# GNN kernel: bf16 split of the node table shared between ScalarE and VectorE, prologue reordering and scratch moves, one more selected tile per iteration, and an output finished in two pieces

A Trainium2 kernel in raw Bass, reviewed for correctness before it was run.

## The reference

~~~python
import numpy as np
import jax
import jax.numpy as jnp
def _softmax(x, axis=-1):
    return jax.nn.softmax(x, axis=axis)
def _gelu(x):
    return jax.nn.gelu(x, approximate=True)
def _silu(x):
    return jax.nn.silu(x)
def _sigmoid(x):
    return jax.nn.sigmoid(x)
def _layernorm(x, axis=-1, eps=1e-05):
    m = jnp.mean(x, axis=axis, keepdims=True)
    v = jnp.var(x, axis=axis, keepdims=True)
    return (x - m) / jnp.sqrt(v + eps)
def _scatter_add(tgt, idx, src, axis=0):
    return tgt.at[idx].add(src)
def _segment_sum(src, seg, n):
    return jax.ops.segment_sum(src, seg, n)
kernel_name = 'mk_gnn_preln_d1_gnn_r8_5e6148'
def setup_inputs(seed: int=0):
    np.random.seed(seed)
    _w = jnp.asarray
    def _rec_inputs():
        import jax
        import jax.numpy as jnp
        _gk = jax.random.key(seed)
        x = -0.0005121 + 1.001 * jax.random.normal(jax.random.fold_in(_gk, 1), (12500, 32), jnp.float32)
        src = jax.random.randint(jax.random.fold_in(_gk, 2), (400000,), 0, 12500, jnp.int32)
        dst = jax.random.randint(jax.random.fold_in(_gk, 3), (400000,), 0, 12500, jnp.int32)
        _o = jnp.argsort(dst, stable=True)
        src = src[_o]
        dst = dst[_o]
        edge_attr_16 = 0.00012405 + 0.99998 * jax.random.normal(jax.random.fold_in(_gk, 11), (400000, 16), jnp.float32)
        edge_type_8 = jax.random.randint(jax.random.fold_in(_gk, 13), (400000,), 0, 8, jnp.int32)
        node_type_4 = jax.random.randint(jax.random.fold_in(_gk, 14), (12500,), 0, 4, jnp.int32)
        return (x, src, dst, edge_attr_16, edge_type_8, node_type_4)
    x, src, dst, edge_attr_16, edge_type_8, node_type_4 = _rec_inputs()
    def _L0_gnn_setup():
        import jax, jax.numpy as jnp
        import numpy as np
        N = 12500
        E = 200000
        IN = 32
        OUT = 32
        NT = 4
        ET = 8
        ETE = 16
        ED = 16
        EAE = 16
        SLOPE = 0.2
        def _lrelu(v):
            return jnp.where(v >= 0, v, SLOPE * v)
        key = jax.random.key(seed)
        ks = jax.random.split(key, 10)
        x = jax.random.normal(ks[0], (N, IN), jnp.float32)
        edge_index = jax.random.randint(ks[1], (2, E), 0, N)
        node_type = jax.random.randint(ks[2], (N,), 0, NT)
        edge_type = jax.random.randint(ks[3], (E,), 0, ET)
        edge_attr = jax.random.normal(ks[4], (E, ED), jnp.float32)
        s = 1.0 / np.sqrt(IN)
        hetero_w = jax.random.uniform(ks[5], (NT, IN, OUT), jnp.float32, -s, s)
        hetero_b = jnp.zeros((NT, OUT), jnp.float32)
        edge_type_emb = jax.random.normal(ks[6], (ET, ETE), jnp.float32)
        edge_attr_w = jax.random.normal(ks[7], (ED, EAE), jnp.float32) / np.sqrt(ED)
        att_w = jax.random.normal(ks[8], (2 * OUT + ETE + EAE, 1), jnp.float32) * 0.1
        lin_w = jax.random.normal(ks[9], (OUT + EAE, OUT), jnp.float32) / np.sqrt(OUT + EAE)
        return dict(x=x, edge_attr=edge_attr, hetero_w=hetero_w, hetero_b=hetero_b, edge_type_emb=edge_type_emb, edge_attr_w=edge_attr_w, att_w=att_w, lin_w=lin_w, edge_index=edge_index, node_type=node_type, edge_type=edge_type)
    _L0_gnn_all = _L0_gnn_setup()
    _L0_gnn_in = {k: v for k, v in _L0_gnn_all.items() if k in ('hetero_w', 'hetero_b', 'edge_type_emb', 'edge_attr_w', 'att_w', 'lin_w')}
    del _L0_gnn_all
    return {'x': x, 'src': src, 'dst': dst, 'edge_attr_16': edge_attr_16, 'edge_type_8': edge_type_8, 'node_type_4': node_type_4, 'L0_gnn_hetero_w': _L0_gnn_in['hetero_w'], 'L0_gnn_hetero_b': _L0_gnn_in['hetero_b'], 'L0_gnn_edge_type_emb': _L0_gnn_in['edge_type_emb'], 'L0_gnn_edge_attr_w': _L0_gnn_in['edge_attr_w'], 'L0_gnn_att_w': _L0_gnn_in['att_w'], 'L0_gnn_lin_w': _L0_gnn_in['lin_w']}
def reference(x, src, dst, edge_attr_16, edge_type_8, node_type_4, L0_gnn_hetero_w, L0_gnn_hetero_b, L0_gnn_edge_type_emb, L0_gnn_edge_attr_w, L0_gnn_att_w, L0_gnn_lin_w):
    import jax
    import jax.numpy as jnp
    def _L0_gnn_ref(x, edge_attr, hetero_w, hetero_b, edge_type_emb, edge_attr_w, att_w, lin_w, edge_index, node_type, edge_type):
        import jax, jax.numpy as jnp
        import numpy as np
        N = 12500
        E = 200000
        IN = 32
        OUT = 32
        NT = 4
        ET = 8
        ETE = 16
        ED = 16
        EAE = 16
        SLOPE = 0.2
        def _lrelu(v):
            return jnp.where(v >= 0, v, SLOPE * v)
        xl = jnp.einsum('ni,nio->no', x, hetero_w[node_type]) + hetero_b[node_type]
        src, dst = (edge_index[0], edge_index[1])
        ete = _lrelu(edge_type_emb[edge_type])
        eae = _lrelu(edge_attr @ edge_attr_w)
        x_i = xl[dst]
        x_j = xl[src]
        alpha = _lrelu(jnp.concatenate([x_i, x_j, ete, eae], axis=-1) @ att_w)
        amax = jax.ops.segment_max(alpha, dst, num_segments=N)
        alpha = jnp.exp(alpha - amax[dst])
        denom = jax.ops.segment_sum(alpha, dst, num_segments=N)
        alpha = alpha / (denom[dst] + 1e-16)
        msg = jnp.concatenate([x_j, eae], axis=-1) @ lin_w * alpha
        out = jax.ops.segment_sum(msg, dst, num_segments=N)
        return out
    edge_index = jnp.stack([src, dst])
    h = jnp.maximum(_layernorm(x, axis=-1), 0.0)
    x = x + _L0_gnn_ref(h, edge_attr_16, L0_gnn_hetero_w, L0_gnn_hetero_b, L0_gnn_edge_type_emb, L0_gnn_edge_attr_w, L0_gnn_att_w, L0_gnn_lin_w, edge_index, node_type_4, edge_type_8)
    return x
_drawn_inputs = setup_inputs
def setup_inputs(seed=0):
    import zlib
    import numpy as np
    out = dict(_drawn_inputs(seed))
    spreads = {'L0_gnn_hetero_b': (0.0, 0.1)}
    factors = {'L0_gnn_edge_type_emb': 4.747}
    for name, (base, spread) in spreads.items():
        noise = np.random.default_rng([zlib.crc32(name.encode()), seed]).standard_normal(out[name].shape)
        drawn = base * np.exp(spread * noise) if base else spread * noise
        out[name] = jnp.asarray(drawn.astype(out[name].dtype))
    for name, factor in factors.items():
        out[name] = (out[name] * factor).astype(out[name].dtype)
    return out
~~~

## The kernel before

This version passed the check below.

Parts that the change does not touch are left out, as marked.

~~~python
import concourse.bass as bass
from concourse import mybir
from contextlib import ExitStack
N_NODES = 12500
N_EDGES = 400000
F_IN = 32
F_EDGE = 16
N_NODE_TYPES = 4
N_EDGE_TYPES = 8
SLOPE = 0.2
P = 128
EPP = N_EDGES // P
NPP = -(-N_NODES // P)
N_PAD = P * NPP
T = 25
CHUNKS = EPP // T
U = 5
ITERS = CHUNKS // U
TS = (4, 3, 4, 3, 3)
TS_BEFORE = (0, 4, 7, 11, 14)
TS_ITER = sum(TS)
TSM = max(TS)
SEL = CHUNKS * TSM
G = 5
TG = T // G
YW = F_IN + 2
NG = 7
GN = NPP // NG
VW = F_IN + 1
RW = F_IN + 3
META = 3 * T + 1
BIG = 3.0e38
ROUND = 12582912.0
N7 = 7
NODE_ITERS = NPP // N7
WARM_UP = 14
MB = N7 * N_NODE_TYPES
def gnn_kernel(nc, x, meta, dst_rows, dst_tmajor, sel_src, row_edges, row_last, edge_attr_t, node_type,
               hetero_wT, hetero_bT, edge_type_emb, edge_attr_w, att_w, lin_w, out):
    fp32, bf16, i32 = mybir.dt.float32, mybir.dt.bfloat16, mybir.dt.int32
    ALU, ACT, AX = mybir.AluOpType, mybir.ActivationFunctionType, mybir.AxisListType
    ds = bass.ds
    table_dram = nc.dram_tensor("table_dram", (N_PAD, YW), fp32, kind="Internal").ap()
    dst_hi_dram = nc.dram_tensor("dst_hi_dram", (CHUNKS, T * P), bf16, kind="Internal").ap()
    sel_code_dram = nc.dram_tensor("sel_code_dram", (CHUNKS, TSM * P), mybir.dt.float16, kind="Internal").ap()
    rows_dram = nc.dram_tensor("rows_dram", (N_EDGES + N_PAD, RW), fp32, kind="Internal").ap()
# ... lines 47 to 50 left out
    with ctx:
        def sb(name, shape, dt=fp32):
            return ctx.enter_context(nc.sbuf_tensor(name, shape, dt))
        def sem(name):
            return ctx.enter_context(nc.semaphore(name))
# ... lines 56 to 84 left out
        last_rows = node_buf[:].rearrange("p (n f) -> p n f", f=RW)
        def in_node_buf(at, shape, parts=P):
            size = shape[0] * shape[1]
            return node_buf[0:parts, at:at + size].rearrange("p (a b) -> p a b", b=shape[1])
# ... lines 89 to 130 left out
        sel_node = sb("sel_node", [P, SEL])
        code_sb = [dst_f[:, (NG + u) * (TSM * P // 2):(NG + u + 1) * (TSM * P // 2)].bitcast(mybir.dt.float16)
                   for u in range(U)]
        sel_onehot = dst_f[:, 0:NG * TSM * P // 2].bitcast(bf16).rearrange("p (g e) -> p g e", g=NG)
        sel_mask = sb("sel_mask", [P, TSM, GN])
        sel_prod = h[:].rearrange("p n f -> p (n f)")[:, T * NPP:T * NPP + VW * GN].rearrange("p (f n) -> p f n", n=GN)
        sel_tmp = [parts[:].rearrange("p k g m -> p (k g m)").bitcast(fp32)[:, k * 2 * SEL:(k + 1) * 2 * SEL] for k in range(4)]
        differ = sb("differ", [P, P], bf16)
        sign_sums = sb("sign_sums", [P, NPP])
        sign_parts = sb("sign_parts", [P, 3, NPP], bf16)
        cnt = sb("cnt", [P, NPP])
        pos = sb("pos", [P, NPP], i32)
        redge_i = sb("redge_i", [P, 4], i32)
# ... lines 144 to 165 left out
        def bank(name, n=1):
            return ctx.enter_context(nc.psum_tensor(name, [P, n, 512], fp32))
# ... lines 168 to 195 left out
        hm_ready = sem("hm_ready")
        hmT_mm = sem("hmT_mm")
        hmT_sb = sem("hmT_sb")
        tab_mm = sem("tab_mm")
        tab_sb = sem("tab_sb")
        table_out = sem("table_out")
        hi_ready = sem("hi_ready")
        hi_out = sem("hi_out")
        s_parts = sem("s_parts")
        sel_in = sem("sel_in")
        codes_ready = sem("codes_ready")
        codes_out = sem("codes_out")
        code_in = [sem(f"code_in{u}") for u in range(U)]
        sel_first_ready = sem("sel_first_ready")
        sel_onehot_ready = sem("sel_onehot_ready")
        parts_ready = sem("parts_ready")
        sel_mm = sem("sel_mm")
        sel_read = sem("sel_read")
        gather_turns = sem("gather_turns")
        meta_in = [sem(f"meta_in{u}") for u in range(U)]
        attr_in = [sem(f"attr_in{u}") for u in range(U)]
        hib_in = [sem(f"hib_in{u}") for u in range(U)]
# ... lines 218 to 259 left out
        merge_wT_mm = sem("merge_wT_mm")
        merge_wT_sb = sem("merge_wT_sb")
        merge_sum_mm = sem("merge_sum_mm")
        merge_row_ready = sem("merge_row_ready")
        merge_out = sem("merge_out")
        joined_out = sem("joined_out")
        last_in = sem("last_in")
        out_ready = sem("out_ready")
        out_done = sem("out_done")
        def count(n):
            return n + 1
        def selected(i, u):
            return i * TS_ITER + TS_BEFORE[u]
# ... lines 273 to 280 left out
        def _(sp):
# ... lines 282 to 287 left out
            def load_attr(c, u):
                sp.dma_start(attr_sb[u][:], edge_attr_t[:, ds(c, 1), :].rearrange("k a m -> k (a m)")).then_inc(
                    attr_in[u], 16)
            sp.dma_start(x_sb, x).then_inc(x_in, 16)
            sp.dma_start(ntype[:], node_type).then_inc(x_in, 16)
            for dst, src in ((scores_w[:, 0:F_IN], lin_w[0:F_IN, :]),
# ... lines 294 to 298 left out
                             (redge_i[:], row_edges), (rlast_i[:], row_last.partition_broadcast(P))):
                sp.dma_start(dst, src).then_inc(weights_in, 16)
            sp.dma_start(dst_i, dst_tmajor).then_inc(dst_in, 16)
            for u in range(U):
                sp.dma_start(meta_sb[u][:], meta[:, u, :]).then_inc(meta_in[u], 16)
            sp.wait_ge(zeroed, 2)
            for g in range(G):
# ... lines 306 to 308 left out
                sp.dma_start(msg_w[k, g * VW + F_IN:(g + 1) * VW],
                             att_w[2 * F_IN + F_EDGE:2 * F_IN + 2 * F_EDGE, :]).then_inc(diag_in, 16)
            for u in range(U):
                load_attr(u, u)
            sp.wait_ge(tab_sb, NODE_ITERS + 2)
            sp.dma_start(table_dram.rearrange("(p n) f -> p n f", p=P), table).then_inc(table_out, 16)
            sp.wait_ge(hi_ready, 1)
            sp.dma_start(dst_hi_dram.rearrange("c (a b) -> (c a b)", a=1).rearrange("(p e) -> p e", p=P),
                         hi_b).then_inc(hi_out, 16)
            sp.dma_start(sel_tmp[0].bitcast(i32), sel_src).then_inc(sel_in, 16)
            sp.dma_start(dst_i, dst_rows).then_inc(dst_in, 16)
            sp.wait_ge(hi_out, 16)
            for u in range(U):
                load_hib(u, u)
            sp.wait_ge(codes_ready, 1)
            sp.dma_start(sel_code_dram.rearrange("c (a b) -> (c a b)", a=1).rearrange("(p e) -> p e", p=P),
                         sel_code[:]).then_inc(codes_out, 16)
# ... lines 326 to 329 left out
            sp.wait_ge(node_rows_ready, 1)
            sp.dma_start(node_rows, tile_rows[:].unsqueeze(1).broadcast_to([P, NPP, RW])).then_inc(node_rows_out, 16)
            with sp.Fori(1, ITERS) as i:
                for u in range(U):
                    sp.wait_ge(sums_ready, count(i * U + u + 1 - U))
                    sp.dma_start(meta_sb[u][:], meta[:, ds(i * U + u, 1), :].rearrange("p a m -> p (a m)")).then_inc(
                        meta_in[u], 16)
                    load_hib(i * U + u, u)
# ... lines 338 to 342 left out
            sp.wait_ge(sel_mm, count(ITERS * TS_ITER))
            sp.dma_start(x_sb, x).then_inc(x_in, 16)
            with sp.If(flag < 1):
                sp.dma_start(tails[:], rows_pm[:, EPP - 1, :]).then_inc(tails_in, 16)
                sp.wait_ge(tails_in, 16)
            with sp.If(flag >= 1):
                sp.wait_ge(node_rows_out, 16)
                with sp.Fori(0, EPP) as t:
                    sp.dma_start(tile_rows[:], rows_pm[:, ds(t, 1), :].rearrange("p a f -> p (a f)")).then_inc(
                        tile_in, 16)
                    sp.dma_start(next_row[:], rows_after[:, ds(t, 1), VW:RW].rearrange("p a f -> p (a f)")).then_inc(tile_in, 16)
                    sp.wait_ge(merge_row_ready, t + 1)
                    sp.sem_inc(sp_turns, 1)
            sp.wait_ge(out_ready, 1)
            sp.dma_start(out, h[:]).then_inc(out_done, 16)
            sp.wait_ge(out_done, 16)
            sp.wait_ge(table_out, 16)
        @block.gpsimd
        def _(pool):
            nc.gpsimd.memset(attr_w[:], 0.0).then_inc(zeroed, 1)
            nc.gpsimd.memset(msg_w[:], 0.0).then_inc(zeroed, 1)
            nc.gpsimd.memset(ident[:], 0.0).then_inc(consts, 1)
# ... lines 365 to 374 left out
            with pool.Fori(0, ITERS) as i:
                for u in range(U):
                    pool.wait_ge(meta_in[u], (i + 1) * 16)
                    pool.sem_inc(gather_turns, 1)
                    for t in range(T - TS[u]):
                        nc.gpsimd.indirect_dma_start(
                            gath[u][:, t, :], None, table_dram,
                            bass.IndirectOffsetOnAxis(ap=meta_sb[u][:, t:t + 1], axis=0)).then_inc(gathered[u], 16)
            for u in range(U):
                pool.wait_ge(stored[u], 16 * ITERS + 1)
            flag = is_unsorted(pool)
            with pool.If(flag < 1):
                pool.wait_ge(head_idx_ready, 1)
                nc.gpsimd.indirect_dma_start(own[:], None, rows_dram,
                                             bass.IndirectOffsetOnAxis(ap=head_idx[:, 0:1], axis=0)).then_inc(own_in, 16)
                pool.wait_ge(joined_ready, 1)
                nc.gpsimd.indirect_dma_start(rows_dram, bass.IndirectOffsetOnAxis(ap=head_idx[:, 1:2], axis=0),
                                             joined[:], None, bounds_check=N_EDGES - 1, oob_is_err=False).then_inc(
                    joined_out, 16)
                pool.wait_ge(joined_out, 16)
            with pool.If(flag >= 1):
                pool.wait_ge(node_rows_out, 16)
                with pool.Fori(0, EPP) as t:
                    pool.wait_ge(merge_idx_ready, t + 1)
                    pool.sem_inc(gather_turns, 1)
                    nc.gpsimd.indirect_dma_start(
                        own[:], None, rows_dram,
                        bass.IndirectOffsetOnAxis(ap=merge_idx[:, 0:1], axis=0)).then_inc(node_in, 16)
                    pool.wait_ge(merge_row_ready, t + 1)
                    pool.sem_inc(gather_turns, 1)
# ... lines 405 to 408 left out
                    pool.sem_inc(gather_turns, 1)
            pool.wait_ge(pos_ready, 1)
            pool.wait_ge(node_rows_out, 16)
            for n in range(NPP):
                nc.gpsimd.indirect_dma_start(
                    last_rows[:, n, :], None, rows_dram,
                    bass.IndirectOffsetOnAxis(ap=pos[:, n:n + 1], axis=0)).then_inc(last_in, 16)
        @block.scalar
        def _(act):
            start_at_one(act, hmT_sb, rows_sums, *stored)
            act.wait_ge(node_w_mm, 1)
            nc.scalar.copy(node_w[:], ps_misc[:, 0, 0:YW])
            nc.scalar.copy(node_b[:], ps_misc[0:MB, 0, YW:2 * YW]).then_inc(node_w_sb, 1)
            act.wait_ge(var_ready, 1)
            nc.scalar.sqrt(stat[:, 3, :], stat[:, 2, :]).then_inc(dev_ready, 1)
            with act.Fori(0, NODE_ITERS // 2) as i:
                for k in range(2):
                    n = i * 2 + k
                    act.wait_ge(hmT_mm, n + 1)
                    act.wait_ge(tab_mm, n + 1)
                    for b, w in enumerate((4 * P, 3 * P)):
                        last = nc.scalar.copy(hmT[k][:, b * 4 * P:b * 4 * P + w], ps_hmT[k][:, b, 0:w])
                    last.then_inc(hmT_sb, 1)
            act.wait_ge(head_counted, 1)
            act.wait_ge(table_out, 16)
            act.wait_ge(parts_ready, 1)
            def scale_attr(c):
                act.wait_ge(attr_mm, c + 1)
                act.wait_ge(eae_ready, count(c))
                nc.scalar.mul(eae_s, ps_attr[0:G * F_EDGE, :, 0:TG * P // 2], SLOPE).then_inc(eae_scaled, 1)
            def chunk(i, u, final):
                c = i * U + u
                act.wait_ge(places_ready, c + 1)
                act.wait_ge(signs_mm, count(c))
                for t in range(T):
                    nc.scalar.activation(sign_hi[:, t, :], half128[:], ACT.Sign, bias=hic[u][:, t:t + 1],
                                         scale=-1.0)
                    last = nc.scalar.activation(sign_lo[:, t, :], half128[:, 0:NPP], ACT.Sign,
                                                bias=loc[u][:, t:t + 1], scale=-1.0)
                last.then_inc(signs_ready, 1)
                act.wait_ge(args_ready, c + 1)
                nc.scalar.activation(wts[:], args[:], ACT.Exp).then_inc(exp_done, 1)
                act.wait_ge(stored[u], i * 16 + 1)
                nc.scalar.copy(rows[u][:, :, VW], mrun[:, 1:T + 1])
                nc.scalar.copy(rows[u][:, :, VW + 1], dstc[u][:, 1:T + 1])
                act.wait_ge(exp_done, c + 1)
                act.wait_ge(sums_ready, count(c))
                nc.scalar.copy(keep[:, :, 1:T + 1], wts[:, 1:2, :].broadcast_to([P, VW, T])).then_inc(
                    keep_ready, 1)
                if not final:
                    scale_attr(c + 1)
                act.wait_ge(sums_ready, count(c + 1))
                nc.scalar.copy(rows[u][:, :, 0:VW], sums[:, :, 1:T + 1].rearrange("p f t -> p t f")).then_inc(
                    rows_sums, 1)
                act.wait_ge(rows_sums, count(c + 1))
                act.dma_start(rows_pm[:, ds(c * T, T), :], rows[u][:]).then_inc(stored[u], 16)
            scale_attr(0)
            with act.Fori(0, ITERS - 1) as i:
# ... lines 467 to 471 left out
            with act.If(flag < 1):
                act.wait_ge(targs_ready, 1)
                nc.scalar.activation(wtail[:], mtail[:], ACT.Exp)
                nc.scalar.activation(fix[:, 2:3], fix[:, 1:2], ACT.Exp).then_inc(texp_done, 1)
            with act.If(flag >= 1):
                with act.Fori(0, EPP) as t:
                    act.wait_ge(merge_args, t + 1)
                    nc.scalar.activation(wtail[:], mtail[:], ACT.Exp)
                    nc.scalar.activation(fix[:, 2:3], fix[:, 1:2], ACT.Exp).then_inc(merge_exp, 1)
        @block.tensor
        def _(pe):
# ... lines 483 to 492 left out
            def transposes(n, k):
# ... lines 494 to 498 left out
                for j in range(N7):
                    last = nc.tensor.transpose(ps_hmT[k][:, j // 4, j % 4 * P:(j % 4 + 1) * P], hm[k][:, j, :],
                                               ident[:])
                last.then_inc(hmT_mm, 1)
            def products(n, k):
                pe.wait_ge(hmT_sb, count(n + 1))
# ... lines 505 to 557 left out
            def chunk(i, u, final):
# ... lines 559 to 572 left out
                for g in range(TG):
                    last = nc.tensor.matmul(ps_msg[:, g // 3, g % 3 * G * VW:(g % 3 + 1) * G * VW],
                                            eae_flat[:, g * P:(g + 1) * P], msg_w[:], start=True, stop=True)
                last.then_inc(msg_mm, 1)
                dst_scores(c, 4)
                if not final:
# ... lines 579 to 582 left out
                for t in range(T):
                    last = nc.tensor.matmul(ps_signs, sign_hi[:, t, :], sign_lo[:, t, :], start=(t == 0),
                                            stop=(t == T - 1))
                last.then_inc(signs_mm, 1)
                if not final:
                    for j in range(3, TS[after[1]]):
                        select(*after, j)
            attr_product(0, 0)
            pe.wait_ge(parts_ready, 1)
            for j in range(TS[0]):
                select(0, 0, j)
# ... lines 594 to 599 left out
            for k in range(3):
                last = nc.tensor.matmul(ps_misc[:, 1, 0:NPP], differ[:], sign_parts[:, k, :], start=(k == 0),
                                        stop=(k == 2))
            last.then_inc(differ_mm, 1)
            flag = is_unsorted(pe)
            with pe.If(flag < 1):
# ... lines 606 to 624 left out
        def _(dve):
# ... lines 626 to 629 left out
            def done(ins, at=0):
                steps[0] += 1
                ins.then_inc(dve_step, 1)
                dve.wait_ge(dve_step, at + steps[0])
            def step(ins):
                steps[0] += 1
                ins.then_inc(dve_step, 1)
                return steps[0]
            def need(k, at):
                dve.wait_ge(dve_step, at + k)
            def stage(own_steps):
                taken = [0]
                def stage_done(ins, at=0):
                    taken[0] += 1
                    ins.then_inc(own_steps, 1)
                    dve.wait_ge(own_steps, at + taken[0])
                return stage_done
            v.memset(keep[:, :, 0:1], 0.0)
            v.memset(sums[:], 0.0).then_inc(zeros_ready, 1)
            v.memset(sign_sums[:], 0.0)
            v.memset(tile_rows[:, 0:VW], 0.0)
            v.memset(tile_rows[:, VW:VW + 1], -BIG)
            v.memset(tile_rows[:, VW + 1:RW], -1.0).then_inc(node_rows_ready, 1)
            v.memset(ps_signs, 0.0)
            done(v.memset(mrun[:], 0.0))
            dve.wait_ge(weights_in, 9 * 16)
            v.tensor_copy(het_bT7[:], het_bT[:].unsqueeze(1).broadcast_to([F_IN, N7, N_NODE_TYPES])).then_inc(
                node_b7_ready, 1)
            dve.wait_ge(x_in, 32)
# ... lines 659 to 678 left out
            v.tensor_tensor(node_b7[:], node_b[:].unsqueeze(1).broadcast_to([MB, N7, YW]),
                            group_sel[:].unsqueeze(2).broadcast_to([MB, N7, YW]), ALU.mult).then_inc(node_b7_ready, 1)
            def by_type(n, k):
                v.tensor_tensor(hm[k][:].rearrange("p n (k f) -> p n k f", f=F_IN),
# ... lines 683 to 691 left out
            def table_rows(n, k):
                dve.wait_ge(tab_mm, n + 3)
                v.tensor_scalar(table[:, ds(n * N7, N7), :],
                                ps_misc[:, k, 0:N7 * YW].rearrange("p (n f) -> p n f", f=YW), 1.0, None,
                                ALU.mult).then_inc(tab_sb, 1)
            by_type(0, 0)
            by_type(1, 1)
# ... lines 699 to 701 left out
                by_type(i * 2 + 2, 0)
                table_rows(i * 2, 0)
                by_type(i * 2 + 3, 1)
                table_rows(i * 2 + 1, 1)
            from_psum(NODE_ITERS - 2, 0)
            from_psum(NODE_ITERS - 1, 1)
            table_rows(NODE_ITERS - 2, 0)
            table_rows(NODE_ITERS - 1, 1)
            dve.wait_ge(tab_sb, NODE_ITERS + 2)
            score = table[:, :, F_IN + 1]
            done(v.tensor_copy(s_dst[:, 0, :], score))
            done(v.tensor_tensor(s_rest[:], score, s_dst[:, 0, :], ALU.subtract))
            done(v.tensor_copy(s_dst[:, 1, :], s_rest[:]))
            done(v.tensor_tensor(s_rest[:], s_rest[:], s_dst[:, 1, :], ALU.subtract))
            v.tensor_copy(s_dst[:, 2, :], s_rest[:]).then_inc(s_parts, 1)
            def div98(to, src, at=0):
                done(v.tensor_scalar(to, src, 1.0 / NPP, 0.5 / NPP - 0.5, ALU.mult, ALU.add), at)
                done(v.tensor_scalar(to, to, ROUND, ROUND, ALU.add, ALU.subtract), at)
            dve.wait_ge(dst_in, 16)
            done(v.tensor_copy(dst_f[:], dst_i))
            div98(hi_f[:], dst_f[:])
            v.tensor_copy(hi_b, hi_f[:]).then_inc(hi_ready, 1)
            dve.wait_ge(sel_in, 16)
            node, row, group = sel_tmp[1:4]
            done(v.tensor_copy(node, sel_tmp[0].bitcast(i32)))
            div98(row, node)
            done(v.scalar_tensor_tensor(node, row, -float(NPP), node, ALU.mult, ALU.add))
            done(v.tensor_scalar(group, node, 1.0 / GN, 0.5 / GN - 0.5, ALU.mult, ALU.add))
            done(v.tensor_scalar(group, group, ROUND, ROUND, ALU.add, ALU.subtract))
            v.scalar_tensor_tensor(sel_code[:], group[:, 0:SEL], float(P), row[:, 0:SEL], ALU.mult,
                                   ALU.add).then_inc(codes_ready, 1)
            done(v.scalar_tensor_tensor(sel_node[:], group[:, SEL:2 * SEL], -float(GN), node[:, SEL:2 * SEL], ALU.mult,
                                        ALU.add))
            done(v.scalar_tensor_tensor(emb_act[:], emb[:], SLOPE, emb[:], ALU.mult, ALU.max))
            done(v.tensor_tensor(emb_act[:], emb_act[:], att_type[:].unsqueeze(1).broadcast_to(
                [P, N_EDGE_TYPES, F_EDGE]), ALU.mult))
            done(v.tensor_reduce(type_score[:], emb_act[:], AX.X, ALU.add))
            v.tensor_scalar(half128[:], free128[:], 0.5, None, ALU.add)
            done(v.tensor_scalar(wtail[:], free128[:], part[:, 0:1], None, ALU.subtract))
            v.tensor_scalar(mtail[:], wtail[:], 1.0, None, ALU.is_equal)
            done(v.tensor_scalar(wtailT[:], wtail[:], -(P - 1.0), None, ALU.is_equal))
            done(v.tensor_tensor(mtail[:], wtailT[:], mtail[:], ALU.subtract))
            v.tensor_tensor(differ[:], ident[:], mtail[:], ALU.add)
            done(v.tensor_copy(redge[:], redge_i[:]))
            done(v.tensor_copy(rlast[:], rlast_i[:]))
            dve.wait_ge(dst_in, 32)
            done(v.tensor_copy(dst_f[:], dst_i))
            v.memset(before_me[:], 1.0)
            done(v.scalar_tensor_tensor(hi_f[:, 0:EPP - 1], dst_f[:, 0:EPP - 1], 1.0, dst_f[:, 1:EPP], ALU.mult,
                                        ALU.is_gt, accum_out=falls[:, 0:1]))
            done(v.tensor_tensor(falls[:, 1:2], redge[:, 2:3], redge[:, 0:1], ALU.is_gt))
            v.tensor_tensor(falls[:, 0:1], falls[:, 0:1], falls[:, 1:2], ALU.add).then_inc(falls_ready, 1)
            dve.wait_ge(falls_mm, 1)
            done(v.tensor_scalar(unsorted[:], ps_misc[:, 0, 0:1], 1.0, None, ALU.min))
            v.tensor_copy(unsorted_i[:], unsorted[:]).then_inc(unsorted_ready, 1)
            v.tensor_scalar(dst_f[:], dst_f[:], redge[:, 0:1], 0.0, ALU.is_equal, ALU.add,
                            accum_out=head[:, 0:1]).then_inc(head_counted, 1)
            dve.wait_ge(head_counted, 1)
            done(v.scalar_tensor_tensor(head[:, 1:2], part[:], float(EPP), head[:, 0:1], ALU.mult, ALU.add))
            done(v.tensor_scalar(head[:, 1:2], head[:, 1:2], -1.0, None, ALU.add))
            done(v.tensor_tensor(head[:, 2:3], redge[:, 0:1], redge[:, 2:3], ALU.is_equal))
            done(v.tensor_tensor(head[:, 3:4], redge[:, 1:2], redge[:, 3:4], ALU.is_equal))
            done(v.scalar_tensor_tensor(head[:, 3:4], head[:, 0:1], float(EPP), head[:, 3:4], ALU.is_equal, ALU.mult))
            done(v.scalar_tensor_tensor(head[:, 4:5], head[:, 3:4], 0.0, head[:, 2:3], ALU.is_equal, ALU.mult))
            done(v.tensor_scalar(head[:, 5:6], head[:, 4:5], -float(2 ** 21), float(2 ** 21), ALU.mult, ALU.add))
            done(v.tensor_tensor(head[:, 5:6], head[:, 5:6], head[:, 1:2], ALU.add))
            done(v.tensor_copy(head_idx[:, 0:1], head[:, 1:2]))
            done(v.tensor_copy(head_idx[:, 1:2], head[:, 5:6]))
            done(v.tensor_scalar(contrib[:], free128[:], part[:, 0:1], None, ALU.is_lt))
            done(v.scalar_tensor_tensor(contrib[:], rlast[:], redge[:, 0:1], contrib[:], ALU.is_equal, ALU.mult))
            rest = rows[0][:].rearrange("p a b -> p (a b)")[:, 0:VW * GN].rearrange("p (f n) -> p f n", n=GN)
            for g in range(NG):
                whole = table[:, g * GN:(g + 1) * GN, 0:VW].rearrange("p n f -> p f n")
                part_of = [parts[:, k, g, :].rearrange("p (f n) -> p f n", n=GN) for k in range(3)]
                done(v.tensor_copy(part_of[0], whole))
                done(v.tensor_tensor(rest, whole, part_of[0], ALU.subtract))
                done(v.tensor_copy(part_of[1], rest))
                done(v.tensor_tensor(rest, rest, part_of[1], ALU.subtract))
                last = v.tensor_copy(part_of[2], rest)
                if g < NG - 1:
                    done(last)
            last.then_inc(parts_ready, 1)
            dve.wait_ge(parts_ready, 1)
            def select_onehots(u, tiles, ready):
                for g in range(NG):
                    last = v.tensor_scalar(sel_onehot[:, g, tiles], code_sb[u][:, tiles], part_group[:, g:g + 1],
                                           None, ALU.is_equal)
                last.then_inc(ready, 1)
            def select_first(i, u):
                c = i * U + u
                dve.wait_ge(code_in[u], (i + 1) * 16)
                if not isinstance(c, int) or c:
                    dve.wait_ge(sel_mm, count(selected(i, u) - TS[u - 1] + 1))
                select_onehots(u, slice(0, P), sel_first_ready)
            def select_others(i, u):
# ... lines 797 to 801 left out
            def take_product(i, u, j):
                dve.wait_ge(sel_mm, count(selected(i, u) + j + 1))
                v.tensor_tensor(sel_prod, ps_sel[:, j % 2, 0:VW * GN].rearrange("p (f n) -> p f n", n=GN),
                                sel_mask[:, j:j + 1, :].broadcast_to([P, VW, GN]), ALU.mult).then_inc(sel_read, 1)
            def take_sum(i, u, j):
                dve.wait_ge(sel_read, count(selected(i, u) + j + 1))
                return step(v.tensor_reduce(gath[u][:, T - 1 - j, 0:VW], sel_prod, AX.X, ALU.add))
            def picks(c, u, g):
                dve.wait_ge(pick_mm, count(c * TG + g + 1))
                for j in range(G):
                    t = g * G + j
                    v.scalar_tensor_tensor(pick[:, t, :], free98[:], loc[u][:, t:t + 1],
                                           ps_pick[:, g % 2, j * NPP:(j + 1) * NPP], ALU.is_equal, ALU.mult,
                                           accum_out=dscore[:, t:t + 1]).then_inc(picked, 1)
            placed = [0]
            def place(n, i, u, at=0):
                if n == 0:
                    dve.wait_ge(meta_in[u], (i + 1) * 16)
                    placed[0] = step(v.tensor_copy(dstc[u][:], meta_sb[u][:, T:2 * T + 1]))
                    return
                need(placed[0], at)
                if n == 1:
                    placed[0] = step(v.tensor_scalar(hic[u][:], dstc[u][:, 1:T + 1], 1.0 / NPP, 0.5 / NPP - 0.5,
                                                     ALU.mult, ALU.add))
                elif n == 2:
                    placed[0] = step(v.tensor_scalar(hic[u][:], hic[u][:], ROUND, ROUND, ALU.add, ALU.subtract))
                else:
                    v.scalar_tensor_tensor(loc[u][:], hic[u][:], -float(NPP), dstc[u][:, 1:T + 1], ALU.mult,
                                           ALU.add).then_inc(places_ready, 1)
            def sum_signs(c):
                dve.wait_ge(signs_mm, count(c))
                dve.wait_ge(signs_summed, count(c))
                v.tensor_tensor(sign_sums[:], sign_sums[:], ps_signs, ALU.add).then_inc(signs_summed, 1)
            def dst_onehot(i, u):
                dve.wait_ge(hib_in[u], (i + 1) * 16)
                v.tensor_scalar(onehot[:], hib_sb[u][:], part[:, 0:1], None, ALU.is_equal).then_inc(
                    onehot_ready, 1)
            def chunk(i, u, at, final):
# ... lines 840 to 843 left out
                k_type = step(v.tensor_copy(etc[:], m[:, 2 * T + 1:3 * T + 1]))
                dve.wait_ge(places_ready, c + 1)
                picks(c, u, 0)
                need(k_type, at)
# ... lines 848 to 878 left out
                k_score = step(v.tensor_tensor(escore[:], escore[:], dscore[:], ALU.add))
                dve.wait_ge(gathered[u], (i + 1) * (16 * (T - TS[u])))
                dve.wait_ge(msg_mm, count(c + 1))
                v.tensor_tensor(msg[:, 0:3 * G, :], gath[u][:, 0:3 * G, 0:VW],
# ... lines 883 to 903 left out
                need(k, at)
                v.tensor_tensor(args[:, 1, :], args[:, 1, :], mrun[:, 1:T + 1], ALU.subtract).then_inc(
                    args_ready, 1)
                if not final:
# ... lines 908 to 928 left out
                if not final:
                    for j in range(3, TS[after[1]]):
                        need(k_take, at)
                        take_product(*after, j)
                        k_take = take_sum(*after, j)
            dve.wait_ge(table_out, 16)
            for n in range(4):
                place(n, 0, 0)
            select_first(0, 0)
            need(select_others(0, 0), 0)
            dst_onehot(0, 0)
            for j in range(TS[0]):
                take_product(0, 0, j)
                need(take_sum(0, 0, j), 0)
            select_first(0, 1)
            before = steps[0]
            STEPS = U * 16 + TS_ITER
# ... lines 946 to 967 left out
            done(v.scalar_tensor_tensor(cnt[:], scale[:, 0, :], unsorted[:, 0:1], cnt[:], ALU.mult, ALU.add))
            v.tensor_copy(pos[:], cnt[:]).then_inc(pos_ready, 1)
            flag = is_unsorted(dve)
            with dve.If(flag < 1):
                joined_step = stage(join_step)
                dve.wait_ge(tails_in, 16)
                v.tensor_copy(mtail[:], tails[:, VW:VW + 1].broadcast_to([P, P])).then_inc(head_idx_ready, 1)
                dve.wait_ge(mtail_mm, 1)
                joined_step(v.tensor_tensor(mtail[:], ps_misc[:, 0, 0:P], contrib[:], ALU.mult))
# ... lines 977 to 981 left out
                joined_step(v.tensor_tensor(fix[:, 1:2], own[:, VW:VW + 1], fix[:, 0:1], ALU.subtract))
                v.tensor_scalar(mtail[:], mtail[:], fix[:, 0:1], None, ALU.subtract).then_inc(targs_ready, 1)
                dve.wait_ge(wtailT_mm, 1)
                v.tensor_copy(wtailT[:], ps_misc[:, 0, P:2 * P]).then_inc(wtailT_sb, 1)
# ... lines 986 to 990 left out
            with dve.If(flag >= 1):
# ... lines 992 to 994 left out
                STEPS = 14
                with dve.Fori(0, EPP) as t:
# ... lines 997 to 1007 left out
                    v.tensor_copy(mtail[:], mg[:, 3:4].broadcast_to([P, P]))
                    v.tensor_copy(contrib[:], tile_rows[:, VW:VW + 1].broadcast_to([P, P])).then_inc(merge_keys, 1)
                    v.tensor_scalar(merge_idx[:, 0:1], tile_rows[:, VW + 1:RW], float(N_EDGES), None,
                                    ALU.add).then_inc(merge_idx_ready, 1)
# ... lines 1012 to 1025 left out
                    v.tensor_tensor(fix[:, 1:2], own[:, VW:VW + 1], fix[:, 0:1], ALU.subtract)
                    v.tensor_scalar(mtail[:], mtail[:], fix[:, 0:1], None, ALU.subtract).then_inc(merge_args, 1)
                    dve.wait_ge(merge_wT_mm, t + 1)
                    v.tensor_copy(wtailT[:], ps_misc[:, 1, 0:P]).then_inc(merge_wT_sb, 1)
                    v.tensor_copy(joined[:, VW:VW + 1], fix[:, 0:1])
                    v.tensor_copy(joined[:, VW + 1:RW], tile_rows[:, VW + 1:RW])
                    dve.wait_ge(merge_sum_mm, t + 1)
                    v.scalar_tensor_tensor(joined[:, 0:VW], own[:, 0:VW], fix[:, 2:3],
                                           ps_misc[:, 1, 2 * P:2 * P + VW], ALU.mult,
                                           ALU.add).then_inc(merge_row_ready, 1)
            finished = stage(last_step)
            dve.wait_ge(last_in, 16 * NPP)
            dve.wait_ge(x_in, 48)
            finished(v.tensor_tensor(scale[:, 0, :], last_rows[:, :, VW + 1], node_id[:, 0:NPP], ALU.is_equal))
            finished(v.tensor_scalar(scale[:, 1, :], last_rows[:, :, F_IN], 1e-16, None, ALU.add))
            finished(v.reciprocal(scale[:, 1, :], scale[:, 1, :]))
            finished(v.tensor_tensor(scale[:, 0, :], scale[:, 0, :], scale[:, 1, :], ALU.mult))
            finished(v.tensor_tensor(h[:], last_rows[:, :, 0:F_IN], scale[:, 0, :].unsqueeze(2).broadcast_to(
                [P, NPP, F_IN]), ALU.mult))
            v.tensor_tensor(h[:], h[:], x_sb, ALU.add).then_inc(out_ready, 1)
def kernel(x, src, dst, edge_attr_16, edge_type_8, node_type_4, L0_gnn_hetero_w, L0_gnn_hetero_b,
           L0_gnn_edge_type_emb, L0_gnn_edge_attr_w, L0_gnn_att_w, L0_gnn_lin_w):
    import numpy as np
    import concourse.bacc as bacc
    from concourse.bass_utils import run_bass_kernel_spmd
    x, src, dst = np.asarray(x), np.asarray(src), np.asarray(dst)
# ... lines 1052 to 1082 left out
    for name in list(arrays):
        arrays[name] = np.ascontiguousarray(arrays[name])
        args.append(nc.dram_tensor(name, arrays[name].shape, mybir.dt.from_np(arrays[name].dtype),
                                   kind="ExternalInput").ap())
    out = nc.dram_tensor("out_dram", (P, NPP, F_IN), mybir.dt.float32, kind="ExternalOutput").ap()
# ... lines 1088 to 1091 left out
~~~

## The change

The change shortens the parts of the kernel around the main loop. The three-way bf16 split of the node table runs as a ping-pong, with ScalarE copying and VectorE subtracting, and each of the seven groups has its own remainder buffer. The row-order `dst` load starts earlier because it goes straight into `dst_f`, and the selection scratch moves from `parts` to `h`. One more source tile per five chunks is fetched by the PE selection instead of the Pool gather, and the last scaling and store run in pieces of 80 and 18 nodes so that they overlap the final gathers.

~~~diff
--- before.py
+++ after.py
@@ -15,9 +15,9 @@
 T = 25
 CHUNKS = EPP // T
 U = 5
 ITERS = CHUNKS // U
-TS = (4, 3, 4, 3, 3)
+TS = (4, 3, 4, 3, 4)
 TS_BEFORE = (0, 4, 7, 11, 14)
 TS_ITER = sum(TS)
 TSM = max(TS)
 SEL = CHUNKS * TSM
@@ -33,8 +33,9 @@
 ROUND = 12582912.0
 N7 = 7
 NODE_ITERS = NPP // N7
 WARM_UP = 14
+PIECE = 80
 MB = N7 * N_NODE_TYPES
 def gnn_kernel(nc, x, meta, dst_rows, dst_tmajor, sel_src, row_edges, row_last, edge_attr_t, node_type,
                hetero_wT, hetero_bT, edge_type_emb, edge_attr_w, att_w, lin_w, out):
     fp32, bf16, i32 = mybir.dt.float32, mybir.dt.bfloat16, mybir.dt.int32
@@ -133,9 +134,14 @@
                    for u in range(U)]
         sel_onehot = dst_f[:, 0:NG * TSM * P // 2].bitcast(bf16).rearrange("p (g e) -> p g e", g=NG)
         sel_mask = sb("sel_mask", [P, TSM, GN])
         sel_prod = h[:].rearrange("p n f -> p (n f)")[:, T * NPP:T * NPP + VW * GN].rearrange("p (f n) -> p f n", n=GN)
-        sel_tmp = [parts[:].rearrange("p k g m -> p (k g m)").bitcast(fp32)[:, k * 2 * SEL:(k + 1) * 2 * SEL] for k in range(4)]
+        table_group = [table[:, g * GN:(g + 1) * GN, 0:VW].rearrange("p n f -> p f n") for g in range(NG)]
+        part_rest = [b[:].rearrange("p a b -> p (a b)")[:, 0:VW * GN].rearrange("p (f n) -> p f n", n=GN)
+                     for b in (*rows, *hm)]
+        def part_of(k, g):
+            return parts[:, k, g, :].rearrange("p (f n) -> p f n", n=GN)
+        sel_tmp = [h[:].rearrange("p n f -> p (n f)")[:, k * 2 * SEL:(k + 1) * 2 * SEL] for k in range(3)]
         differ = sb("differ", [P, P], bf16)
         sign_sums = sb("sign_sums", [P, NPP])
         sign_parts = sb("sign_parts", [P, 3, NPP], bf16)
         cnt = sb("cnt", [P, NPP])
@@ -198,8 +204,9 @@
         hmT_sb = sem("hmT_sb")
         tab_mm = sem("tab_mm")
         tab_sb = sem("tab_sb")
         table_out = sem("table_out")
+        dst_used = sem("dst_used")
         hi_ready = sem("hi_ready")
         hi_out = sem("hi_out")
         s_parts = sem("s_parts")
         sel_in = sem("sel_in")
@@ -207,8 +214,10 @@
         codes_out = sem("codes_out")
         code_in = [sem(f"code_in{u}") for u in range(U)]
         sel_first_ready = sem("sel_first_ready")
         sel_onehot_ready = sem("sel_onehot_ready")
+        part_copied = sem("part_copied")
+        rest_ready = sem("rest_ready")
         parts_ready = sem("parts_ready")
         sel_mm = sem("sel_mm")
         sel_read = sem("sel_read")
         gather_turns = sem("gather_turns")
@@ -262,9 +271,9 @@
         merge_sum_mm = sem("merge_sum_mm")
         merge_row_ready = sem("merge_row_ready")
         merge_out = sem("merge_out")
         joined_out = sem("joined_out")
-        last_in = sem("last_in")
+        last_in = [sem(f"last_in{k}") for k in range(2)]
         out_ready = sem("out_ready")
         out_done = sem("out_done")
         def count(n):
             return n + 1
@@ -311,13 +320,14 @@
             for u in range(U):
                 load_attr(u, u)
             sp.wait_ge(tab_sb, NODE_ITERS + 2)
             sp.dma_start(table_dram.rearrange("(p n) f -> p n f", p=P), table).then_inc(table_out, 16)
+            sp.wait_ge(dst_used, 1)
+            sp.dma_start(dst_f[:].bitcast(i32), dst_rows).then_inc(dst_in, 16)
             sp.wait_ge(hi_ready, 1)
             sp.dma_start(dst_hi_dram.rearrange("c (a b) -> (c a b)", a=1).rearrange("(p e) -> p e", p=P),
                          hi_b).then_inc(hi_out, 16)
             sp.dma_start(sel_tmp[0].bitcast(i32), sel_src).then_inc(sel_in, 16)
-            sp.dma_start(dst_i, dst_rows).then_inc(dst_in, 16)
             sp.wait_ge(hi_out, 16)
             for u in range(U):
                 load_hib(u, u)
             sp.wait_ge(codes_ready, 1)
@@ -352,11 +362,12 @@
                         tile_in, 16)
                     sp.dma_start(next_row[:], rows_after[:, ds(t, 1), VW:RW].rearrange("p a f -> p (a f)")).then_inc(tile_in, 16)
                     sp.wait_ge(merge_row_ready, t + 1)
                     sp.sem_inc(sp_turns, 1)
-            sp.wait_ge(out_ready, 1)
-            sp.dma_start(out, h[:]).then_inc(out_done, 16)
-            sp.wait_ge(out_done, 16)
+            for k, n in enumerate((slice(0, PIECE), slice(PIECE, NPP))):
+                sp.wait_ge(out_ready, k + 1)
+                sp.dma_start(out[:, n, :], h[:, n, :]).then_inc(out_done, 16)
+            sp.wait_ge(out_done, 32)
             sp.wait_ge(table_out, 16)
         @block.gpsimd
         def _(pool):
             nc.gpsimd.memset(attr_w[:], 0.0).then_inc(zeroed, 1)
@@ -411,9 +422,9 @@
             pool.wait_ge(node_rows_out, 16)
             for n in range(NPP):
                 nc.gpsimd.indirect_dma_start(
                     last_rows[:, n, :], None, rows_dram,
-                    bass.IndirectOffsetOnAxis(ap=pos[:, n:n + 1], axis=0)).then_inc(last_in, 16)
+                    bass.IndirectOffsetOnAxis(ap=pos[:, n:n + 1], axis=0)).then_inc(last_in[n >= PIECE], 16)
         @block.scalar
         def _(act):
             start_at_one(act, hmT_sb, rows_sums, *stored)
             act.wait_ge(node_w_mm, 1)
@@ -428,11 +439,21 @@
                     act.wait_ge(tab_mm, n + 1)
                     for b, w in enumerate((4 * P, 3 * P)):
                         last = nc.scalar.copy(hmT[k][:, b * 4 * P:b * 4 * P + w], ps_hmT[k][:, b, 0:w])
                     last.then_inc(hmT_sb, 1)
+            act.wait_ge(tab_sb, NODE_ITERS + 2)
+            for g in range(NG):
+                nc.scalar.copy(part_of(0, g), table_group[g]).then_inc(part_copied, 1)
+            for g in range(NG):
+                act.wait_ge(rest_ready, g + 1)
+                nc.scalar.copy(part_of(1, g), part_rest[g]).then_inc(part_copied, 1)
+            for g in range(NG):
+                act.wait_ge(rest_ready, NG + g + 1)
+                last = nc.scalar.copy(part_of(2, g), part_rest[g])
+            last.then_inc(parts_ready, 1)
+            act.wait_ge(parts_ready, 1)
             act.wait_ge(head_counted, 1)
             act.wait_ge(table_out, 16)
-            act.wait_ge(parts_ready, 1)
             def scale_attr(c):
                 act.wait_ge(attr_mm, c + 1)
                 act.wait_ge(eae_ready, count(c))
                 nc.scalar.mul(eae_s, ps_attr[0:G * F_EDGE, :, 0:TG * P // 2], SLOPE).then_inc(eae_scaled, 1)
@@ -643,8 +664,23 @@
                     taken[0] += 1
                     ins.then_inc(own_steps, 1)
                     dve.wait_ge(own_steps, at + taken[0])
                 return stage_done
+            placed = [0]
+            def place(n, i, u, at=0):
+                if n == 0:
+                    dve.wait_ge(meta_in[u], (i + 1) * 16)
+                    placed[0] = step(v.tensor_copy(dstc[u][:], meta_sb[u][:, T:2 * T + 1]))
+                    return
+                need(placed[0], at)
+                if n == 1:
+                    placed[0] = step(v.tensor_scalar(hic[u][:], dstc[u][:, 1:T + 1], 1.0 / NPP, 0.5 / NPP - 0.5,
+                                                     ALU.mult, ALU.add))
+                elif n == 2:
+                    placed[0] = step(v.tensor_scalar(hic[u][:], hic[u][:], ROUND, ROUND, ALU.add, ALU.subtract))
+                else:
+                    v.scalar_tensor_tensor(loc[u][:], hic[u][:], -float(NPP), dstc[u][:, 1:T + 1], ALU.mult,
+                                           ALU.add).then_inc(places_ready, 1)
             v.memset(keep[:, :, 0:1], 0.0)
             v.memset(sums[:], 0.0).then_inc(zeros_ready, 1)
             v.memset(sign_sums[:], 0.0)
             v.memset(tile_rows[:, 0:VW], 0.0)
@@ -704,8 +740,13 @@
                 by_type(i * 2 + 3, 1)
                 table_rows(i * 2 + 1, 1)
             from_psum(NODE_ITERS - 2, 0)
             from_psum(NODE_ITERS - 1, 1)
+            def div98(to, src):
+                done(v.tensor_scalar(to, src, 1.0 / NPP, 0.5 / NPP - 0.5, ALU.mult, ALU.add))
+                done(v.tensor_scalar(to, to, ROUND, ROUND, ALU.add, ALU.subtract))
+            dve.wait_ge(dst_in, 16)
+            done(v.tensor_copy(dst_f[:], dst_i))
             table_rows(NODE_ITERS - 2, 0)
             table_rows(NODE_ITERS - 1, 1)
             dve.wait_ge(tab_sb, NODE_ITERS + 2)
             score = table[:, :, F_IN + 1]
@@ -713,18 +754,21 @@
             done(v.tensor_tensor(s_rest[:], score, s_dst[:, 0, :], ALU.subtract))
             done(v.tensor_copy(s_dst[:, 1, :], s_rest[:]))
             done(v.tensor_tensor(s_rest[:], s_rest[:], s_dst[:, 1, :], ALU.subtract))
             v.tensor_copy(s_dst[:, 2, :], s_rest[:]).then_inc(s_parts, 1)
-            def div98(to, src, at=0):
-                done(v.tensor_scalar(to, src, 1.0 / NPP, 0.5 / NPP - 0.5, ALU.mult, ALU.add), at)
-                done(v.tensor_scalar(to, to, ROUND, ROUND, ALU.add, ALU.subtract), at)
-            dve.wait_ge(dst_in, 16)
-            done(v.tensor_copy(dst_f[:], dst_i))
-            div98(hi_f[:], dst_f[:])
+            v.tensor_scalar(hi_f[:], dst_f[:], 1.0 / NPP, 0.5 / NPP - 0.5, ALU.mult, ALU.add).then_inc(dst_used, 1)
+            dve.wait_ge(dst_used, 1)
+            done(v.tensor_scalar(hi_f[:], hi_f[:], ROUND, ROUND, ALU.add, ALU.subtract))
             v.tensor_copy(hi_b, hi_f[:]).then_inc(hi_ready, 1)
+            for g in range(NG):
+                dve.wait_ge(part_copied, g + 1)
+                v.tensor_tensor(part_rest[g], table_group[g], part_of(0, g), ALU.subtract).then_inc(rest_ready, 1)
+            for g in range(NG):
+                dve.wait_ge(part_copied, NG + g + 1)
+                v.tensor_tensor(part_rest[g], part_rest[g], part_of(1, g), ALU.subtract).then_inc(rest_ready, 1)
             dve.wait_ge(sel_in, 16)
-            node, row, group = sel_tmp[1:4]
-            done(v.tensor_copy(node, sel_tmp[0].bitcast(i32)))
+            group, node, row = sel_tmp
+            done(v.tensor_copy(node, group.bitcast(i32)))
             div98(row, node)
             done(v.scalar_tensor_tensor(node, row, -float(NPP), node, ALU.mult, ALU.add))
             done(v.tensor_scalar(group, node, 1.0 / GN, 0.5 / GN - 0.5, ALU.mult, ALU.add))
             done(v.tensor_scalar(group, group, ROUND, ROUND, ALU.add, ALU.subtract))
@@ -735,8 +779,10 @@
             done(v.scalar_tensor_tensor(emb_act[:], emb[:], SLOPE, emb[:], ALU.mult, ALU.max))
             done(v.tensor_tensor(emb_act[:], emb_act[:], att_type[:].unsqueeze(1).broadcast_to(
                 [P, N_EDGE_TYPES, F_EDGE]), ALU.mult))
             done(v.tensor_reduce(type_score[:], emb_act[:], AX.X, ALU.add))
+            for n in range(4):
+                place(n, 0, 0)
             v.tensor_scalar(half128[:], free128[:], 0.5, None, ALU.add)
             done(v.tensor_scalar(wtail[:], free128[:], part[:, 0:1], None, ALU.subtract))
             v.tensor_scalar(mtail[:], wtail[:], 1.0, None, ALU.is_equal)
             done(v.tensor_scalar(wtailT[:], wtail[:], -(P - 1.0), None, ALU.is_equal))
@@ -744,18 +790,19 @@
             v.tensor_tensor(differ[:], ident[:], mtail[:], ALU.add)
             done(v.tensor_copy(redge[:], redge_i[:]))
             done(v.tensor_copy(rlast[:], rlast_i[:]))
             dve.wait_ge(dst_in, 32)
-            done(v.tensor_copy(dst_f[:], dst_i))
+            dve.wait_ge(hi_ready, 1)
+            done(v.tensor_copy(hi_f[:], dst_f[:].bitcast(i32)))
             v.memset(before_me[:], 1.0)
-            done(v.scalar_tensor_tensor(hi_f[:, 0:EPP - 1], dst_f[:, 0:EPP - 1], 1.0, dst_f[:, 1:EPP], ALU.mult,
+            done(v.scalar_tensor_tensor(dst_f[:, 0:EPP - 1], hi_f[:, 0:EPP - 1], 1.0, hi_f[:, 1:EPP], ALU.mult,
                                         ALU.is_gt, accum_out=falls[:, 0:1]))
             done(v.tensor_tensor(falls[:, 1:2], redge[:, 2:3], redge[:, 0:1], ALU.is_gt))
             v.tensor_tensor(falls[:, 0:1], falls[:, 0:1], falls[:, 1:2], ALU.add).then_inc(falls_ready, 1)
             dve.wait_ge(falls_mm, 1)
             done(v.tensor_scalar(unsorted[:], ps_misc[:, 0, 0:1], 1.0, None, ALU.min))
             v.tensor_copy(unsorted_i[:], unsorted[:]).then_inc(unsorted_ready, 1)
-            v.tensor_scalar(dst_f[:], dst_f[:], redge[:, 0:1], 0.0, ALU.is_equal, ALU.add,
+            v.tensor_scalar(dst_f[:], hi_f[:], redge[:, 0:1], 0.0, ALU.is_equal, ALU.add,
                             accum_out=head[:, 0:1]).then_inc(head_counted, 1)
             dve.wait_ge(head_counted, 1)
             done(v.scalar_tensor_tensor(head[:, 1:2], part[:], float(EPP), head[:, 0:1], ALU.mult, ALU.add))
             done(v.tensor_scalar(head[:, 1:2], head[:, 1:2], -1.0, None, ALU.add))
@@ -768,21 +815,8 @@
             done(v.tensor_copy(head_idx[:, 0:1], head[:, 1:2]))
             done(v.tensor_copy(head_idx[:, 1:2], head[:, 5:6]))
             done(v.tensor_scalar(contrib[:], free128[:], part[:, 0:1], None, ALU.is_lt))
             done(v.scalar_tensor_tensor(contrib[:], rlast[:], redge[:, 0:1], contrib[:], ALU.is_equal, ALU.mult))
-            rest = rows[0][:].rearrange("p a b -> p (a b)")[:, 0:VW * GN].rearrange("p (f n) -> p f n", n=GN)
-            for g in range(NG):
-                whole = table[:, g * GN:(g + 1) * GN, 0:VW].rearrange("p n f -> p f n")
-                part_of = [parts[:, k, g, :].rearrange("p (f n) -> p f n", n=GN) for k in range(3)]
-                done(v.tensor_copy(part_of[0], whole))
-                done(v.tensor_tensor(rest, whole, part_of[0], ALU.subtract))
-                done(v.tensor_copy(part_of[1], rest))
-                done(v.tensor_tensor(rest, rest, part_of[1], ALU.subtract))
-                last = v.tensor_copy(part_of[2], rest)
-                if g < NG - 1:
-                    done(last)
-            last.then_inc(parts_ready, 1)
-            dve.wait_ge(parts_ready, 1)
             def select_onehots(u, tiles, ready):
                 for g in range(NG):
                     last = v.tensor_scalar(sel_onehot[:, g, tiles], code_sb[u][:, tiles], part_group[:, g:g + 1],
                                            None, ALU.is_equal)
@@ -812,23 +846,8 @@
                     t = g * G + j
                     v.scalar_tensor_tensor(pick[:, t, :], free98[:], loc[u][:, t:t + 1],
                                            ps_pick[:, g % 2, j * NPP:(j + 1) * NPP], ALU.is_equal, ALU.mult,
                                            accum_out=dscore[:, t:t + 1]).then_inc(picked, 1)
-            placed = [0]
-            def place(n, i, u, at=0):
-                if n == 0:
-                    dve.wait_ge(meta_in[u], (i + 1) * 16)
-                    placed[0] = step(v.tensor_copy(dstc[u][:], meta_sb[u][:, T:2 * T + 1]))
-                    return
-                need(placed[0], at)
-                if n == 1:
-                    placed[0] = step(v.tensor_scalar(hic[u][:], dstc[u][:, 1:T + 1], 1.0 / NPP, 0.5 / NPP - 0.5,
-                                                     ALU.mult, ALU.add))
-                elif n == 2:
-                    placed[0] = step(v.tensor_scalar(hic[u][:], hic[u][:], ROUND, ROUND, ALU.add, ALU.subtract))
-                else:
-                    v.scalar_tensor_tensor(loc[u][:], hic[u][:], -float(NPP), dstc[u][:, 1:T + 1], ALU.mult,
-                                           ALU.add).then_inc(places_ready, 1)
             def sum_signs(c):
                 dve.wait_ge(signs_mm, count(c))
                 dve.wait_ge(signs_summed, count(c))
                 v.tensor_tensor(sign_sums[:], sign_sums[:], ps_signs, ALU.add).then_inc(signs_summed, 1)
@@ -931,10 +950,8 @@
                         need(k_take, at)
                         take_product(*after, j)
                         k_take = take_sum(*after, j)
             dve.wait_ge(table_out, 16)
-            for n in range(4):
-                place(n, 0, 0)
             select_first(0, 0)
             need(select_others(0, 0), 0)
             dst_onehot(0, 0)
             for j in range(TS[0]):
@@ -1033,17 +1050,19 @@
                     v.scalar_tensor_tensor(joined[:, 0:VW], own[:, 0:VW], fix[:, 2:3],
                                            ps_misc[:, 1, 2 * P:2 * P + VW], ALU.mult,
                                            ALU.add).then_inc(merge_row_ready, 1)
             finished = stage(last_step)
-            dve.wait_ge(last_in, 16 * NPP)
             dve.wait_ge(x_in, 48)
-            finished(v.tensor_tensor(scale[:, 0, :], last_rows[:, :, VW + 1], node_id[:, 0:NPP], ALU.is_equal))
-            finished(v.tensor_scalar(scale[:, 1, :], last_rows[:, :, F_IN], 1e-16, None, ALU.add))
-            finished(v.reciprocal(scale[:, 1, :], scale[:, 1, :]))
-            finished(v.tensor_tensor(scale[:, 0, :], scale[:, 0, :], scale[:, 1, :], ALU.mult))
-            finished(v.tensor_tensor(h[:], last_rows[:, :, 0:F_IN], scale[:, 0, :].unsqueeze(2).broadcast_to(
-                [P, NPP, F_IN]), ALU.mult))
-            v.tensor_tensor(h[:], h[:], x_sb, ALU.add).then_inc(out_ready, 1)
+            for k, n in enumerate((slice(0, PIECE), slice(PIECE, NPP))):
+                w = n.stop - n.start
+                dve.wait_ge(last_in[k], 16 * w)
+                finished(v.tensor_tensor(scale[:, 0, n], last_rows[:, n, VW + 1], node_id[:, n], ALU.is_equal))
+                finished(v.tensor_scalar(scale[:, 1, n], last_rows[:, n, F_IN], 1e-16, None, ALU.add))
+                finished(v.reciprocal(scale[:, 1, n], scale[:, 1, n]))
+                finished(v.tensor_tensor(scale[:, 0, n], scale[:, 0, n], scale[:, 1, n], ALU.mult))
+                finished(v.tensor_tensor(h[:, n, :], last_rows[:, n, 0:F_IN],
+                                         scale[:, 0, n].unsqueeze(2).broadcast_to([P, w, F_IN]), ALU.mult))
+                v.tensor_tensor(h[:, n, :], h[:, n, :], x_sb[:, n, :], ALU.add).then_inc(out_ready, 1)
 def kernel(x, src, dst, edge_attr_16, edge_type_8, node_type_4, L0_gnn_hetero_w, L0_gnn_hetero_b,
            L0_gnn_edge_type_emb, L0_gnn_edge_attr_w, L0_gnn_att_w, L0_gnn_lin_w):
     import numpy as np
     import concourse.bacc as bacc
~~~

## The check

The check is the build for the chip, then a run in the instruction-level simulator with its race detector on. The run must end, and the outputs must be finite and agree with the reference within bounds. The ways it can end:

A. it passes
B. a data race: two accesses to the same memory (SBUF, PSUM or DRAM) that nothing orders, a PSUM bank conflict among them
C. a semaphore race: a wait that different increments can meet, or an increment or clear that is not ordered with a wait and can change what the wait sees
D. deadlock or hang: instructions wait on each other for ever, whether the build finds the cycle, the simulator stops, or the run times out
E. NaN or inf turns up in an output or on the way
F. wrong values: finite, but they differ from the reference by more than the check allows
G. a read of memory that was never written or still holds another tile's data, or an access out of bounds
H. the build refuses the kernel: no space, an operand or instruction that the hardware rules do not allow, or a check of the builder such as low-precision accumulation
I. the chip stops the program with an error

## The review, before the run

**Table split.**
- ScalarE starts after `act.wait_ge(tab_sb, NODE_ITERS + 2)`, so the table is complete.
- `part_copied` is raised only by ScalarE, 14 times. `rest_ready` is raised only by VectorE, 14 times. VectorE waits for g+1 and then NG+g+1, and ScalarE does the same, so no wait exceeds its supply and no cycle forms.
- The second subtract reads `part_rest[g]`, which VectorE itself wrote. The Trainium skill's VectorE page says such a same-engine read needs a semaphore. Here the chain `rest_ready` g+1, ScalarE copy, `part_copied` NG+g+1 orders it, and it also covers the overwrite after ScalarE's read.
- Each remainder needs 33·14 = 462 floats. `rows[u]` holds 25·35 = 875 and `hm[k]` holds 7·128 = 896, and 5+2 buffers match NG = 7.
- PE's last reads of `hm` precede `tab_mm`, which precedes `tab_sb`. `rows` is next written by ScalarE itself, after its `parts_ready` wait.
- PE still waits for `parts_ready`, now raised once by ScalarE. VectorE drops that wait but writes neither `parts` nor the remainder buffers later in the visible code.
- Later reuse of the table's memory is covered: ScalarE has seen every `rest_ready` and waits for `table_out`. VectorE has seen every `part_copied` and also waits for `table_out`.

**`dst_f` and `hi_f`.**
- The second load waits for `dst_used`, raised by the only remaining reader of the first `dst_f`. That reader follows the `dst_in` wait of 16, so 16 and 32 cannot be confused.
- `hi_f` is overwritten only after `dve.wait_ge(hi_ready, 1)`.
- The fall test and head count swap the two buffers consistently. The last use of both is the instruction that raises `head_counted`, which ScalarE still waits for.

**`sel_tmp` in `h`.**
- Three slices of 1000 floats fit in 98·32 = 3136.
- `h` was last read by `by_type`, which precedes `hi_ready` on VectorE, and the load follows that wait.
- `node` is copied out before `group` overwrites the loaded integers. `sel_prod` at 2450..2912 overlaps `row`, but VectorE writes it later, behind the `dve_step` waits that follow the instruction producing `sel_code`.

**`TS`.**
- TS_ITER is 18, and `TS_BEFORE[4]` = 14 = 18 − 4 still holds. `TSM` stays 4, so `SEL`, the masks and the code buffers keep their sizes.
- The gather count and wait both use `T - TS[u]`, now 21 for u = 4. `STEPS = U * 16 + TS_ITER` absorbs the extra `take_sum`.
- Bank order j%2 across a 4-to-4 boundary is 1 then 0. That is easier than the 3-to-4 boundary, which repeats bank 0 and already worked.

**`place` moved earlier.** It needs only `meta_in[0]`, loaded at the start. Its three steps still come before `before = steps[0]`. `dstc`, `hic` and `loc` are two-dimensional, while `in_node_buf` makes three-dimensional views, so writing them before the `table_out` wait looks safe.

**Tail.**
- `last_in[0]` receives 80·16 and `last_in[1]` receives 18·16. Both waits ask for the full total.
- The two pieces of `h`, `scale` and `last_rows` are disjoint. `out_ready` reaches 2 and `out_done` reaches 32.

**Numerics.** The split is the same arithmetic with the bf16 rounding on ScalarE. Codes up to 6·128+127 = 895 are exact in fp16.

**Least trust.** The omitted allocation lines matter most.
- If `hi_b` were a view of `h`, the `sel_src` load could write bytes that the store of `hi_b` reads, and both are issued before the `hi_out` wait.
- If `hmT` lived in `dst_f`, the earlier `dst_f` copy would race with PE.
- `table`, `rows` and `hm` must be defined above `table_group` and `part_rest`, and no omitted call may still pass `at` to `div98`.

Nothing visible points to any of these. The careful `dst_used` and `hi_ready` waits suggest that the aliases were considered.

Chances: A 79%, B 9%, C 2%, D 3%, E 1%, F 2%, G 1%, H 2%, I 1%.

Forecast: A

## The result

The version passed the check.

## Why

The pass shows no race, hang or wrong value for these inputs. The lines below explain it as far as they are printed.

**Two-piece tail.** VectorE now starts on nodes 0..79 while the gathers for the other 18 may still be in flight. This is safe because each piece has its own semaphore: `.then_inc(last_in[n >= PIECE], 16)` gives 80·16 = 1280 and 18·16 = 288, and `dve.wait_ge(last_in[k], 16 * w)` asks for the full total each time. One shared semaphore with a wait at 1280 would have been a fault. The Trainium skill's DMA page says engines finish independently and increments of several DMAs on one semaphore can fill a count early, so later gathers could stand in for unfinished ones. The store reads `h[:, n, :]` of a finished piece while VectorE writes only the other slice.

**`sel_tmp` moved out of `parts`.** VectorE now uses the selection scratch while ScalarE may still be writing `parts`. Left as views of `parts`, the `sel_src` load would have met ScalarE's copies with nothing between them, and the VectorE arithmetic would have overwritten split parts that PE still needs. In `h`, the three slices cover 0..3000 of 3136 floats. The load follows `sp.wait_ge(hi_ready, 1)`, which comes after VectorE's `tab_sb` wait and therefore after the by-type products. `sel_prod`, at 2450..2912, overlaps `row`, but VectorE writes it only behind later `dve_step` waits, which cover the last use of `row`.

**`dst_f` as a DMA target.** The second load overwrites `dst_f` in place. `sp.wait_ge(dst_used, 1)` holds it until the division that reads the first contents has finished. Without that wait, the load could have replaced time-major indices under the reader. On the other side, `dve.wait_ge(hi_ready, 1)` keeps the new copy into `hi_f` behind the conversion to `hi_b`.

**The split.** `part_copied` and `rest_ready` each receive 14 increments, and no wait asks for more than 14. Each remainder has its own buffer: seven groups, five `rows` and two `hm`, with 462 floats needed against 875 and 896. A single shared `rest`, as before, could not serve these loops: group g+1 could overwrite what ScalarE was still reading, and the second pass reads all seven remainders again after the first pass has made them. `act.wait_ge(parts_ready, 1)` precedes ScalarE's later writes to `rows`.

**One more selected tile.** Only the last entry of `TS` grew, so `TS_BEFORE` stays right: 14 + 4 = 18 = `TS_ITER`. Growing an earlier entry without shifting `TS_BEFORE` would have made tile indices overlap. Chunk 4 gathers 21 columns, and the wait uses `16 * (T - TS[u])`; tile j = 3 writes column 21, which the gathers (0..20) do not touch. In `select_first`, `TS[u - 1]` at u = 0 wraps to `TS[4]`, so the wait becomes `count(18i - 3)`. That is the first tile of the previous chunk, as intended.

**What is not settled.** Several views (`dst_i`, `hi_b`, `table`, `hmT`) are defined in lines left out, so that no overlap with the newly used buffers does harm in this run follows from the pass and not from a line. The inputs sort `dst`, so the branches under `flag >= 1` were not run on real work. No run with a single wait removed is shown, so each slip named above is not run.

## On a chip

The ordering described here rests on semaphores and program order in the code, so it does not depend on the simulator's timing. A chip run is not shown; whether ScalarE's fp32 to bf16 rounding on the chip gives the same three parts, and whether the rearrangement saves time, is left open by everything shown.

## The review in hindsight

The forecast was right. The deciding steps were counting `part_copied` and `rest_ready` to 14 on both sides, tying the second `dst_f` load to `dst_used`, and checking that both `last_in` waits ask for the full total.

One argument was weak. The review said that the earlier `place` looks safe because "`dstc`, `hic` and `loc` are two-dimensional, while `in_node_buf` makes three-dimensional views". The number of dimensions does not show where a buffer lives, since a view can be rearranged or sliced; before the run, the allocation lines, which are left out, were needed to close that point.

It also passed over `TS[u - 1]` in `select_first`, where u = 0 wraps to the entry that changed. That place is sound, but it is one of the waits whose value moves with this change. The doubts about `hi_b` and `hmT` were stated as conditions and given fitting weight.

## What to carry to other kernels

When a final stage is cut into pieces and one piece is waited for while the DMAs of another may be in flight, give the DMAs of each piece their own semaphore and wait for its full total, because a partial count on one shared by DMAs in flight together does not say which transfers landed. When work moves to a second engine, list every scratch view that shares memory with its buffers, since the old engine's own waits and order no longer cover both sides. When one entry of a table of counts changes, recompute each prefix sum, each wait and each wrapped index that uses it.
